# A change to a kernel

A Trainium2 kernel in raw Bass. Each change is traced through the code before it is run; then its result is given, and at the end why.

## The inputs

From the reference program:

~~~python
kernel_name = 'mk_audio_tower_d1_tok_audfeat256_r4_620835'
~~~

The reference program's inputs, by name, type and shape:

~~~text
x: float32 [128, 64, 750]
L0_tok_w: float32 [1, 64]
L0_tok_b: float32 [1]
L0_attn_Q: float32 [8, 32, 64]
L0_attn_K: float32 [8, 32, 64]
L0_attn_VO: float32 [8, 64, 64]
L0_ffn_hl_w: float32 [4, 16, 64]
L0_ffn_hl_b: float32 [4, 16]
L0_ffn_wq: float32 [4, 4, 16, 16]
L0_ffn_wk: float32 [4, 16, 16]
L0_ffn_wv: float32 [4, 16, 16]
L0_ffn_gate_w: float32 [4, 4, 64]
L0_ffn_gate_b: float32 [4, 4]
L0_ffn_ln_g: float32 [16]
L0_ffn_ln_b: float32 [16]
L0_ffn_fc1_w: float32 [16, 16]
L0_ffn_fc1_b: float32 [16]
L0_ffn_fc2_w: float32 [16, 16]
L0_ffn_fc2_b: float32 [16]
L0_ffn_fnorm_g: float32 [16]
L0_ffn_fnorm_b: float32 [16]
L0_ffn_fgate_w: float32 [4, 64]
~~~

## The kernel

This version passes the check below. Parts that the changes do not touch are left out, as marked.

~~~python
from contextlib import ExitStack
import concourse.bass as bass
from concourse import mybir
F32 = mybir.dt.float32
BF16 = mybir.dt.bfloat16
ALU = mybir.AluOpType
ACT = mybir.ActivationFunctionType
AX = mybir.AxisListType
NBATCH, NFEAT, NTIME = 128, 64, 750
KW = 8
NTOK = -(-NTIME // KW)
TP = 96
HEADS, RANK = 8, 32
NH, NE, HD = 4, 4, 16
# ... lines 15 to 21 stand in the diff
    return not isinstance(m, int) or 0 <= m < total
def bcast(ap, axis, n):
    ap = ap.unsqueeze(axis)
    shape = list(ap.shape)
    shape[axis] = n
    return ap.broadcast_to(shape)
def audio_tower(nc, x, tok_w, tok_b, attn_q, attn_k, attn_vo, hl_w, hl_b, wq, wk, wv, gate_w, gate_b,
                ln_g, ln_b, fc1_w, fc1_b, fc2_w, fc2_b, fnorm_g, fnorm_b, fgate_w, out):
    with ExitStack() as ctx:
        def sb(name, shape, dt=F32):
            return ctx.enter_context(nc.sbuf_tensor(name, shape, dt))
        def sem(name):
            return ctx.enter_context(nc.semaphore(name))
        psum = ctx.enter_context(nc.psum_tensor("psum", [128, 8, 512], F32))
        ident_w = sb("ident_w", [128, 128])
        ident = ident_w[:, :]
        neg_half = sb("neg_half", [128, 16])
        eps_c = sb("eps_c", [128, 16])
        tokb = sb("tokb", [128, 1])
        g_w = sb("g_w", [128, 2, 128])
        vo_w = sb("vo_w", [128, HEADS // 2, NFEAT])
# ... lines 43 to 48 stand in the diff
        pool_own = sem("pool_own")
        picked = sem("picked")
        consts_ready = sem("consts_ready")
        tok_loaded = sem("tok_loaded")
        attn_loaded = sem("attn_loaded")
        NPAIR = NBATCH // 2
        GP = 4
        NSLOT = 12
        GQ = GP // 2
        NCH = 6
        tw = sb("tw", [128, 62])
        pick = sb("pick", [128, 2, 32])
        tok_m = sb("tok_m", [128, 16])
        tok_mb = sb("tok_mb", [128, 16])
# ... lines 63 to 86 left out
        ln_bn = sb("ln_bn", [128, NJ, 6])
        ln_mv = sb("ln_mv", [128, NJ, 2])
        ln_ve = sb("ln_ve", [128, NJ])
        ln_rs = sb("ln_rs", [128, NJ])
        spot = sb("spot", [1, 1])
        xc = sb("xc", [128, NJ, NFEAT])
        xn = sb("xn", [128, 4, NJ, 2, NFEAT])
        xT = sb("xT", [128, 2, 4, TP])
        kp = sb("kp", [128, 2, 4, HP, TP])
        mx = sb("mx", [128, NT, 2, HP])
        pl = sb("pl", [128, NT, 2, HP])
        pr = sb("pr", [128, NT, 2, HP])
        pu = sb("pu", [128, NT, 2, HP, TP])
# ... lines 100 to 106 stand in the diff
        GC = NH * HD + NH + NH * NE
        gx = sb("gx", [128, NE, GC])
        gam = sb("gam", [128, 2, HD])
        bet = sb("bet", [128, 2, 2 * HD])
        fc1 = sb("fc1", [128, 128])
        fc2 = sb("fc2", [128, 96])
        wfg = sb("wfg", [128, NH, NFEAT])
        hm = sb("hm", [128, NJ, NH, NFEAT])
        causA = sb("causA", [128, 4, QB], BF16)
        causB = sb("causB", [128, NE, QB], BF16)
        l3_bn = sb("l3_bn", [128, NJ, 6])
        l3_mv = sb("l3_mv", [128, NJ, 2])
        l3_ve = sb("l3_ve", [128, NJ])
# ... lines 120 to 151 left out
        hxm = sb("hxm", [128, 256])
        ft = sb("ft", [128, NJ * NFEAT])
        fl = sb("fl", [128, NJ, NH])
        fe = sb("fe", [128, NJ, NH])
        fm = sb("fm", [128, NJ])
        fs = sb("fs", [128, NJ])
        fr = sb("fr", [128, NJ])
        ho = sb("ho", [128, 2, NJ * NFEAT])
        with ExitStack() as early:
            def first_use(name, shape):
                return early.enter_context(nc.sbuf_tensor(name, shape, F32))
            q_w = first_use("q_w", [RANK, HEADS, NFEAT])
            k_w = first_use("k_w", [RANK, HEADS, NFEAT])
# ... lines 165 to 172 stand in the diff
        ff_loaded = sem("ff_loaded")
        bias_in = sem("bias_in")
        tok_scored = sem("tok_scored")
        tok_shifted = sem("tok_shifted")
        tok_exped = sem("tok_exped")
        tok_normed = sem("tok_normed")
        tok_turned = sem("tok_turned")
        tok_ready = sem("tok_ready")
        g_made = sem("g_made")
        g_ready = sem("g_ready")
        w_split = sem("w_split")
        w_made = sem("w_made")
        w_read = sem("w_read")
        w_made2 = sem("w_made2")
        w_read2 = sem("w_read2")
        x_filled = sem("x_filled")
        x_scaled = sem("x_scaled")
# ... lines 190 to 285 left out
            return psum[:, bank:bank + NH, 0:NE * QB * (j + 1)].rearrange("p n (e u) -> p n e u", e=NE)
        def CT(bank):
            return psum[:, bank, :].rearrange("p (e c) -> p e c", e=NE)
        block = ctx.enter_context(nc.Block())
        @block.sync
        def _(sp):
            def load(n):
                for p in (2 * n, 2 * n + 1):
                    sp.dma_start(xs[:, p % NSLOT, 0:NTIME], x_pairs[p]).then_inc(x_loaded[p % NSLOT], 16)
            for n in range(4):
                load(n)
            sp.dma_start(q_w[:, :, :], attn_q.rearrange("h r d -> r h d")).then_inc(attn_loaded, 16)
            sp.dma_start(k_w[:, :, :], attn_k.rearrange("h r d -> r h d")).then_inc(attn_loaded, 16)
# ... lines 299 to 304 stand in the diff
                sp.dma_start(dst, src, allow_slow_non_contiguous=True).then_inc(ff_loaded, 16)
            sp.wait_ge(zeroed3, 6)
            for n in range(NH):
# ... lines 308 to 324 stand in the diff
            slow(gam[:, 0, :], ln_g.partition_broadcast(128))
            for i in range(2):
                slow(bet[:, 0, HD * i:HD * i + HD], ln_b.partition_broadcast(128))
            slow(gam[:, 1, :], fnorm_g.partition_broadcast(128))
            for i in range(2):
                slow(bet[:, 1, HD * i:HD * i + HD], fnorm_b.partition_broadcast(128))
            def move_v(p):
                sp.dma_start(vb[64:128, p, :, :, :], va[0:64, p, :, :, :]).then_inc(v_moved[p], 16)
                for n in range(1, NH):
                    sp.dma_start(vc[QB * n:QB * n + QB, p, :, :], va[0:QB, p, n, :, :]).then_inc(v_moved[p], 16)
            def store(g, p):
                quad = out[4 * g:4 * g + 4] if isinstance(g, int) else out[bass.ds(4 * g, 4)]
                for b in range(4 if g < NQUAD - 1 else 2):
                    sp.dma_start(quad[b, 0:2 * QB, :].rearrange("(j t) f -> t j f", j=2),
                                 ho[QB * b:QB * b + QB, p, 0:2 * NFEAT].rearrange("t (j f) -> t j f", j=2)).then_inc(out_done[p], 16)
                    sp.dma_start(quad[b, 2 * QB:NTOK, :],
                                 ho[QB * b:QB * b + NTOK - 2 * QB, p, 2 * NFEAT:3 * NFEAT]).then_inc(out_done[p], 16)
            def quad(q):
                for v in range(4):
                    g = 4 * q + v
                    if exists(g - 2, 26):
                        sp.wait_ge(x_filled, 3 * g - 3)
                        load(g - 2 + 6)
                    if exists(g - 4, NQUAD):
                        sp.wait_ge(f_vc, g - 3)
                        move_v(v % 2)
                    if exists(g - 10, NQUAD):
                        if exists(g - 10, TAIL):
                            sp.wait_ge(ho_made, 3 * g - 27)
                        if TAIL <= g - 10 < NQUAD:
                            sp.wait_ge(ho_made_late, 3 * g - 114)
                        store(g - 10, v % 2)
            for q in range(-1, 12):
                quad(q)
            for p in range(2):
# ... lines 360 to 377 stand in the diff
                pool.memset(pick[:, par, 16 * par:16 * par + 16], 1.0).then_inc(picked, 1)
            pool.wait_ge(picked, 2)
            for par in range(2):
                k = pick[:, par, 16 * par:16 * par + 16]
                pool.affine_select(out=k, in_=k, compare_op=ALU.is_ge, fill=0.0, base=0,
                                   pattern=[[-KW, 16]], channel_multiplier=1).then_inc(picked, 1)
            pool.wait_ge(picked, 4)
            for par in range(2):
                k = pick[:, par, 16 * par:16 * par + 16]
                pool.affine_select(out=k, in_=k, compare_op=ALU.is_ge, fill=0.0, base=KW - 1,
                                   pattern=[[KW, 16]], channel_multiplier=-1).then_inc(picked, 1)
            pool.memset(causA[:, :, :], 0.0).then_inc(causal_set, 1)
            pool.memset(causB[:, :, :], 0.0).then_inc(causal_set, 1)
# ... lines 391 to 398 left out
            def ln_power(g):
                pool.tensor_tensor(ln_ve[:, :], ln_mv[:, :, 1], eps_c[:, 12:12 + NJ], ALU.add).then_inc(ln_rstd, 1)
                pool.wait_ge(ln_rstd, 2 * g + 1)
                pool.tensor_tensor(ln_rs[:, :], ln_ve[:, :], neg_half[:, 0:NJ], ALU.pow).then_inc(ln_rstd, 1)
            def ln_apply(g, r):
                pool.tensor_tensor(xc[:, :, :], hj[:, g % HRING:g % HRING + 1, :].rearrange("p o (j f) -> p (o j) f", j=NJ), bcast(ln_mv[:, :, 0], 2, NFEAT),
                                   ALU.subtract).then_inc(ln_done, 1)
                pool.wait_ge(ln_done, 2 * g + 1)
                for a in range(2):
                    ins = pool.tensor_tensor(xn[:, r, :, a, :], xc[:, :, :], bcast(ln_rs[:, :], 2, NFEAT), ALU.mult)
                ins.then_inc(ln_done, 1)
            def norm_p(j):
                p = pu[:, j, :, :, 0:NTOK].rearrange("p a b u -> p (a b) u")
                pool.tensor_tensor(p, p, bcast(pr[:, j, :, :].rearrange("p a b -> p (a b)"), 2, NTOK),
                                   ALU.mult).then_inc(at_normed, 1)
            def power3(g):
                pool.tensor_tensor(l3_ve[:, :], l3_mv[:, :, 1], eps_c[:, 12:12 + NJ], ALU.add).then_inc(ln3_rstd, 1)
# ... lines 416 to 420 left out
            def gate_scale(p):
                pool.tensor_tensor(gn[:, :, :, :].rearrange("p j e (n x) -> p (j e) n x", n=NH),
                                   oc[:, p, :, :, 68:84].rearrange("p j e (n x) -> p (j e) n x", n=NH),
                                   bcast(r3[:, :, :, :].rearrange("p j e n -> p (j e) n"), 3, NE), ALU.mult).then_inc(g_scaled, 1)
            def gate_weight(g):
                pool.tensor_tensor(gw[:, :, :, :], ge[:, :, :, :].rearrange("p j n e -> p j e n"),
                                   bcast(gr[:, :, :], 2, NE), ALU.mult).then_inc(g_weight, 1)
# ... lines 428 to 430 left out
            def gate_mul(p):
                for j in range(NJ):
                    ins = pool.tensor_tensor(op[:, j, :, 0:NE].rearrange("p (n d) e -> p e n d", n=NH),
                                             oc[:, p, j, :, 0:64].rearrange("p e (n d) -> p e n d", n=NH),
                                             bcast(gw[:, j, :, :], 3, HD), ALU.mult)
                ins.then_inc(g_mul, 1)
            def norm_power(g, k, rstd):
                pool.tensor_tensor(st[:, k, 2, :], st[:, k, 1, :], eps_c[:, 0:NJ * NH], ALU.add).then_inc(rstd, 1)
                pool.wait_ge(rstd, 2 * g + 1)
                pool.tensor_tensor(st[:, k, 3, :], st[:, k, 2, :], neg_half[:, 0:NJ * NH], ALU.pow).then_inc(rstd, 1)
            def scale(k, mul):
                y = yc[:, k, :].rearrange("p (a d) -> p a d", d=HD)
                pool.tensor_tensor(y, y, bcast(st[:, k, 3, :], 2, HD), ALU.mult).then_inc(mul, 1)
            def norm_affine(g, k, done, order, dst):
                y = yc[:, k, :].rearrange("p (a d) -> p a d", d=HD)
                pool.tensor_tensor(y, y, bcast(gam[:, k, :], 1, NJ * NH), ALU.mult).then_inc(done, 1)
                pool.wait_ge(done, 2 * g + 1)
                y = yc[:, k, :].rearrange("p (" + order + " c) -> p " + order + " c", c=32, h=2)
                pool.tensor_tensor(dst, y,
                                   bcast(bcast(bet[:, k, :], 1, y.shape[2]), 1, y.shape[1]), ALU.add).then_inc(done, 1)
            def residual():
                z = ft[:, :].rearrange("p (h c) -> p h c", h=2)
                pool.tensor_tensor(z, z, fx[:, :, 0:96], ALU.add).then_inc(z_made, 1)
            def head_mul(p):
                pool.tensor_tensor(hm[:, :, :, :], bcast(fo[:, p, :].rearrange("p (j f) -> p j f", j=NJ), 2, NH), bcast(wfg[:, :, :], 1, NJ),
                                   ALU.mult).then_inc(hm_made, 1)
            def finish(g, p, half):
                pool.tensor_tensor(fe[:, :, :], fe[:, :, :], bcast(fr[:, :], 2, NH), ALU.mult).then_inc(ho_made, 1)
                pool.wait_ge(ho_made, 3 * g + 1)
                o = fo[:, p, :].rearrange("p (a d) -> p a d", d=HD)
                pool.tensor_tensor(o, o, bcast(fe[:, :, :].rearrange("p j n -> p (j n)"), 2, HD), ALU.mult).then_inc(ho_made, 1)
# ... lines 462 to 464 left out
                pool.tensor_tensor(ho[:, p, :], fo[:, p, :], hj[:, g % HRING, :], ALU.add).then_inc(ho_made, 1)
# ... lines 466 to 525 left out
        def _(pe):
            def turn(n, f, bank):
                for i in range(4):
                    pair, c = (f, i) if f < 2 else (i // 2, 4 + i % 2)
                    mm = pe.transpose(x_bank(bank)[:, 128 * i:128 * i + 128],
                                      xs[:, (2 * n + pair) % NSLOT, 128 * c:128 * c + 128], ident)
                mm.then_inc(x_filled, 1)
            def tok_score(n, bank):
                for h in range(GQ):
                    for p in (2 * h, 2 * h + 1):
                        slot = (2 * n + p) % NSLOT
                        pe.wait_ge(x_loaded[slot], 16 * ((2 * n + p) // NSLOT) + 16)
                        for c in range(4):
                            pe.matmul(tok_S(bank)[32 * c:32 * c + 32, :], tw[:, 30 - 2 * p:62 - 2 * p],
                                      xs[:, slot, 128 * c:128 * c + 128], start=(p == 0), stop=False)
                    i = 2 * GQ + h
                    for f in range(2):
                        slot = (2 * n + 2 * h + f) % NSLOT
                        for e in range(2):
                            k = 2 * f + e
                            mm = pe.matmul(tok_S(bank)[32 * k:32 * k + 32, :], tw[:, 30 - 2 * i:62 - 2 * i],
# ... lines 547 to 549 left out
                for par in range(2):
                    for b in range(4):
                        mm = pe.matmul(x_outj(bank)[32 * b:32 * b + 32, :].rearrange("p (j f) -> p j f", j=3), pick[:, par, :],
                                       xt[:, n % 2, b // 2, par::2, b % 2, :], start=(par == 0), stop=(par == 1))
                mm.then_inc(x_pooled, 1)
            def tok_turn(bank):
                pe.transpose(tok_P(bank), tok_e[:, :, :].rearrange("p w k -> p (w k)"), ident).then_inc(tok_turned, 1)
            def make_g(bank):
                pe.wait_ge(attn_loaded, 16 * 4)
                for half in range(2):
                    for i in range(2):
                        for par in range(2):
                            hd = 2 * (2 * i + half) + par
                            mm = pe.matmul(psum[64 * half:64 * half + 64, bank, 64 * (2 * i + par):64 * (2 * i + par) + 64],
# ... lines 564 to 570 stand in the diff
                        mm = pe.matmul(psum[0:HD, bank, c:c + HD], wk_s[:, n, :], wq_s[:, n, e, :], start=True, stop=True)
                mm.then_inc(w_made, 1)
# ... lines 573 to 589 stand in the diff
                    mm = pe.transpose(psum[:, bank, 128 * j:128 * j + 128], xn[:, r, j, :, :].rearrange("p a f -> p (a f)"), ident)
                mm.then_inc(at_turned, 1)
            def project(p, i, low, high):
                for half in range(2):
                    rows = slice(64 * half, 64 * half + 64)
                    mm = pe.matmul(psum[:, (low, high)[half], 0:4 * TP], g_w[rows, i, :], xT[rows, p, :, :].rearrange("p b t -> p (b t)"),
                                   start=True, stop=True)
                mm.then_inc(at_pa if i == 0 else at_pb, 1)
            def score(p, j, low, high):
                for b in range(4):
                    for par in range(2):
                        rows = slice(64 * par, 64 * par + 64)
                        mm = pe.matmul(psum[TB * b:TB * b + TB, (low, high)[par], 0:HP * NTOK],
# ... lines 603 to 619 left out
            def give_out(bank):
                for j in range(NT):
                    for half in range(2):
                        rows = slice(64 * half, 64 * half + 64)
                        mm = pe.matmul(psum[rows, bank, NFEAT * j:NFEAT * j + NFEAT], oT[rows, j, :, :].rearrange("p b t -> p (b t)"),
                                       ident[rows, 64 * half:64 * half + 64], start=True, stop=True)
                mm.then_inc(at_out, 1)
            def front_turn(bank):
                for j in range(NJ):
                    mm = pe.transpose(psum[:, bank, 128 * j:128 * j + 128], xn3[:, j, :, :].rearrange("p a f -> p (a f)"), ident)
# ... lines 630 to 633 left out
            def front_pair(k, low, high):
                front_k(0, wsx[:, :, :].rearrange("p n d -> p (n d)") if k == 0 else aq[:, 1, :, :].rearrange("p n d -> p (n d)"), low)
                front_k(1, aq[:, 0 if k == 0 else 2, :, :].rearrange("p n d -> p (n d)"), high).then_inc(f_ka if k == 0 else f_kb, 1)
            def front_last(low, high):
                front_k(0, aq[:, 3, :, :].rearrange("p n d -> p (n d)"), low)
                for b in range(4):
                    mm = pe.matmul(psum[0:TP, high, 64 * b:64 * b + 64], x3T[64:128, b, :],
                                   wtok[64:128, 0, :, :].rearrange("k n d -> k (n d)"), start=True, stop=True)
                mm.then_inc(f_kc, 1)
            def front_resid(bank):
                for b in range(4):
                    for j in range(NJ):
                        for n in range(NH):
                            c = NFEAT * j + HD * n
                            mm = pe.matmul(psum[QB * b:QB * b + QB, bank, c:c + HD], x3T[0:64, n, QB * j:QB * j + QB], wtok[0:64, 1, n, :],
# ... lines 649 to 664 left out
            def turn_p3(f, bank):
                j = ORDER[PT_J[f]]
                for e in range(NE):
                    if j == 2:
                        src, rows = pu3[2][:, e, f, :], TP
                    elif j == 1:
                        n, a = 2 * (f - 4) + e // 2, e % 2
                        src, rows = pu3[1][:, n, 2 * a:2 * a + 2, :].rearrange("p e u -> p (e u)"), 128
                    else:
                        src, rows = pu3[0][:, e, :, :].rearrange("p n u -> p (n u)"), 128
                    mm = pe.transpose(psum[0:rows, bank, 128 * e:128 * e + 128], src, ident)
# ... lines 676 to 701 left out
            def turn_rest(src, bank, done):
                for h in range(2):
                    mm = pe.transpose(psum[:, bank, 128 * h:128 * h + 128], src[:, h, :], ident)
# ... lines 705 to 711 left out
            def quad(q):
                for v in range(4):
# ... lines 714 to 724 left out
                    if exists(g - 4, NQUAD):
                        pe.wait_ge(c_guarded, 3 * g - 9)
                        if exists(g + 1, NQUAD):
                            pe.wait_ge(x_scaled, 3 * g + 5)
# ... lines 729 to 749 left out
                    if exists(g + 1, NQUAD):
# ... lines 751 to 756 left out
                        elif exists(g, NQUAD):
                            pe.wait_ge(x_scaled, 3 * g + 3)
# ... lines 759 to 768 left out
                    if exists(g - 3, NQUAD):
# ... lines 770 to 774 left out
                        else:
                            pe.wait_ge(x_scaled, 3 * g + 5)
# ... lines 777 to 795 left out
                    if exists(g + 1, NQUAD):
                        pe.wait_ge(x_scaled, 3 * g + 6)
# ... lines 798 to 876 left out
                    if exists(g + 2, NQUAD):
# ... lines 878 to 881 left out
                        elif exists(g + 1, NQUAD):
                            pe.wait_ge(x_scaled, 3 * g + 4)
# ... lines 884 to 896 left out
                    if exists(g - 1, NQUAD):
                        pe.wait_ge(at_oT, g)
                        give_out(4)
                    if exists(g - 2, NQUAD):
                        if exists(g, NQUAD):
                            pe.wait_ge(at_exped, 3 * g + 2)
                        else:
                            pe.wait_ge(t_made, g - 5)
                        if exists(g + 2, NQUAD):
                            pe.wait_ge(x_scaled, 3 * g + 7)
                        else:
                            pe.wait_ge(c_guarded, 3 * g - 8)
                        score3(v % 2, 0, 0)
                    if g - 1 == 0:
                        if exists(g - 1, NQUAD):
                            pe.wait_ge(w_split, 1)
                        make_w(3)
                    if exists(g + 1, NQUAD):
                        pe.wait_ge(ln_done, 2 * g + 4)
                        if exists(g - 1, NQUAD):
                            pe.wait_ge(at_added, g)
                        elif exists(g, NQUAD):
                            pe.wait_ge(at_xT, g + 1)
                        turn_x((v + 1) % 4, 4)
                    if exists(g - 3, NQUAD):
                        pe.wait_ge(c_guarded, 3 * g - 7)
                        turn_p3(5, 7)
                        if exists(g, NQUAD):
                            pe.wait_ge(at_exped, 3 * g + 3)
                        else:
                            pe.wait_ge(c_copied, 3 * g - 10)
                        turn_p3(4, 5)
# ... lines 929 to 956 left out
                            pe.wait_ge(p_copied, 7 * g - 17)
                        mix3((v + 1) % 2, 1, 4, 5)
                    if exists(g + 2, NQUAD):
                        if exists(g - 5, NQUAD):
                            pe.wait_ge(r1_fxc, g - 4)
                        elif exists(g - 3, NQUAD):
                            pe.wait_ge(p_copied, 7 * g - 15)
                        elif exists(g, NQUAD):
                            pe.wait_ge(at_exped, 3 * g + 1)
                        elif exists(g + 1, NQUAD):
                            pe.wait_ge(x_scaled, 3 * g + 5)
                        turn(g + 2, 0, 7)
            for q in range(-1, 12):
# ... lines 970 to 975 stand in the diff
                act.activation(tok_pT[:, n // GQ % 2, :], tok_P(bank), ACT.Copy).then_inc(tok_ready, 1)
            def store_h(n, bank):
                act.activation(hj[:, n % HRING, :], x_outj(bank), ACT.Copy).then_inc(h_pooled, 1)
            def copy_g(bank):
# ... lines 980 to 992 stand in the diff
            def copy_k(p, hp, bank):
                act.activation(kp[:, p, :, hp, :], psum[:, bank, 0:4 * TP].rearrange("p (b t) -> p b t", b=4),
                               ACT.Copy).then_inc(at_q, 1)
            def exp_s(j, low, high):
                for par in range(2):
                    for hp in range(HP):
                        ins = act.activation(pu[:, j, par, hp, 0:NTOK], psum[:, (low, high)[par], NTOK * hp:NTOK * hp + NTOK], ACT.Exp,
                                             bias=mx[:, j, par, hp:hp + 1], scale=-1.0, accum_out=pl[:, j, par, hp:hp + 1])
                ins.then_inc(at_exped, 1)
            def copy_cT(b, bank):
                act.activation(cT[:, :, :, b, :].rearrange("p h j t -> p j h t"),
                               psum[:, bank, 0:HP * TP].rearrange("p (j h t) -> p j h t", j=NT, h=HP), ACT.Copy).then_inc(
                    at_cT, 1)
            def copy_oT(bank):
                act.activation(oT[:, :, :, :].rearrange("p j b t -> p (j b t)"), psum[:, bank, 0:NT * 64], ACT.Copy).then_inc(at_oT, 1)
# ... lines 1008 to 1013 left out
            def front_xT(bank):
                act.activation(x3T[:, :, :].rearrange("p b (j t) -> p j b t", j=NJ),
                               psum[:, bank, 0:NJ * 128].rearrange("p (j b t) -> p j b t", j=NJ, b=4), ACT.Copy).then_inc(f_xT, 1)
            def front_sxT(p, bank):
                act.activation(sxT[:, p, :, :].rearrange("p j (b t) -> p j b t", b=4),
                               psum[:, bank, 0:NJ * 128].rearrange("p (b j t) -> p j b t", j=NJ, b=4), ACT.Copy).then_inc(f_sxT, 1)
            def front_kp(p, e, bank):
                act.activation(kp3[:, p, e, :, :].rearrange("p b t -> p (b t)"), psum[:, bank, 0:NJ * 128],
                               ACT.Copy).then_inc(f_kp, 1)
            def front_res(bank):
                act.activation(op[:, :, :, NE].rearrange("p j c -> p (j c)"), psum[:, bank, 0:NJ * NFEAT], ACT.Copy).then_inc(f_resid, 1)
            def front_vc(p, bank):
                act.activation(va[0:TP, p, :, :, 0:HD].rearrange("k n b d -> k b n d"),
                               psum[0:TP, bank, 0:256].rearrange("k (b n d) -> k b n d", b=4, n=NH), ACT.Copy).then_inc(f_vc, 1)
# ... lines 1028 to 1033 left out
            def copy_c(p, i, bank):
                act.activation(oc[:, p, ORDER[i], :, :].rearrange("p e c -> p (e c)"), psum[:, bank, 0:NE * GC],
                               ACT.Copy).then_inc(c_copied, 1)
            def copy_fxT(bank):
                act.activation(fxT[:, :], psum[:, bank, 0:256], ACT.Copy).then_inc(r1_fxc, 1)
# ... lines 1039 to 1178 left out
        def _(dve):
            def soft_tok(n, bank):
# ... lines 1181 to 1184 left out
                dve.tensor_scalar(tok_mb[:, :], tok_m[:, :], tokb[:, :], None, ALU.add).then_inc(tok_biased, 1)
                dve.wait_ge(tok_biased, G + 1)
                dve.scalar_tensor_tensor(out=tok_e[:, :, :], in0=s, scalar=tokb[:, :], in1=bcast(tok_mb[:, :], 2, KW),
                                         op0=ALU.add, op1=ALU.subtract).then_inc(tok_shifted, 1)
            def norm_tok(n):
                G = n // GQ
                dve.tensor_reduce(tok_l[:, :], tok_e[:, :, :], AX.X, ALU.add).then_inc(tok_summed, 1)
# ... lines 1192 to 1194 left out
                dve.tensor_tensor(tok_e[:, :, :], tok_e[:, :, :], bcast(tok_r[:, :], 2, KW), ALU.mult).then_inc(tok_normed, 1)
            def scale_x(n, f, bank):
                Q, pT_ = n % GQ, tok_pT[:, n // GQ % 2, :]
                i = 2 * Q + f if f < 2 else 2 * GQ + Q
                w = pT_.rearrange("p (k r) -> p k r", r=32)[:, :, 2 * i:2 * i + 2]
                if f < 2:
                    dve.tensor_tensor(xt[:, n % 2, f, 0:4, :, :], x_bank(bank).rearrange("p (k two f) -> p k two f", k=4, two=2),
                                      bcast(w, 3, NFEAT), ALU.mult).then_inc(x_scaled, 1)
                else:
                    w = pT_.rearrange("p (c e r) -> p c e r", c=2, r=32)[:, :, :, 2 * i:2 * i + 2]
                    for c in range(2):
                        ins = dve.tensor_tensor(xt[:, n % 2, c, 4:6, :, :],
                                                x_bank(bank)[:, 256 * c:256 * c + 256].rearrange("p (e two f) -> p e two f", e=2, two=2),
# ... lines 1208 to 1218 stand in the diff
            dve.memset(fc2[:, :], 0.0).then_inc(zeroed3, 1)
            dve.memset(aq[:, :, :, :], 0.0).then_inc(zeroed3, 1)
            dve.memset(wsx[:, :, :], 0.0).then_inc(zeroed3, 1)
            dve.memset(fx[:, :, 96:128], 0.0).then_inc(zeroed3, 1)
            dve.memset(va[:, :, :, :, HD:32], 1.0).then_inc(zeroed4, 1)
            dve.memset(xn3[:, :, :, 0:1], 1.0).then_inc(zeroed4, 1)
            dve.wait_ge(zeroed3, 6)
            dve.memset(wsx[0:1, :, HD:32], 1.0).then_inc(zeroed4, 1)
            dve.memset(wsx[NFEAT:NFEAT + 1, :, HD:32], 1.0).then_inc(zeroed4, 1)
            dve.memset(fx[:, :, 96:97], 1.0).then_inc(zeroed4, 1)
            dve.memset(fc1[96:97, 96:97], 1.0).then_inc(zeroed4, 1)
            dve.wait_ge(pool_own, 1)
# ... lines 1231 to 1237 stand in the diff
                                  -1.0 / HD, None, ALU.add).then_inc(gx_set, 1)
            dve.memset(pu[:, :, :, :, NTOK:TP], 0.0).then_inc(zeroed4, 1)
            dve.wait_ge(tok_loaded, 16 * 3)
            def ln_stats(g):
                for j in range(NJ):
                    ins = dve.bn_stats(ln_bn[:, j, :], hj[:, g % HRING:g % HRING + 1, NFEAT * j:NFEAT * j + NFEAT].rearrange("p o f -> p (o f)"))
                ins.then_inc(ln_stat, 1)
                dve.wait_ge(ln_stat, 2 * g + 1)
                dve.memset(spot[:, :], 0.0)
                for j in range(NJ):
                    ins = dve.bn_aggr(ln_mv[:, j, :], ln_bn[:, j, :])
                ins.then_inc(ln_stat, 1)
            def least(g, j, low, high):
# ... lines 1251 to 1259 left out
            def add_out(g, bank):
                r = hj[:, g % HRING:g % HRING + 1, :].rearrange("p o c -> p (o c)")
                dve.tensor_tensor(r, psum[:, bank, 0:NJ * NFEAT], r, ALU.add).then_inc(at_added, 1)
# ... lines 1263 to 1271 left out
            def soft(g, i, bank):
# ... lines 1273 to 1277 left out
                dve.tensor_tensor(p, S3(j, bank), bcast(mx3[:, i, :, :], 3, QB * (j + 1)),
                                  ALU.subtract).then_inc(shifted, 1)
            def guard(p, i, bank, high=None):
# ... lines 1281 to 1283 left out
                dve.scalar_tensor_tensor(out=ct3[:, i, :, :], in0=bcast(sxT[:, p, ORDER[i], :], 1, NE), scalar=0.0, in1=mixed,
# ... lines 1285 to 1288 left out
            def gate_shift(g):
                dve.tensor_reduce(gl[:, :, :], gn[:, :, :, :].rearrange("p j e c -> p j c e"), AX.X, ALU.add).then_inc(g_shifted, 1)
# ... lines 1291 to 1294 left out
                dve.tensor_tensor(l, l, bcast(gm[:, :], 2, NE), ALU.subtract).then_inc(g_shifted, 1)
            def gate_sum(g):
                dve.tensor_reduce(gs[:, :], ge[:, :, :, :].rearrange("p j n e -> p (j n) e"), AX.X, ALU.add).then_inc(g_inv, 1)
                dve.wait_ge(g_inv, 2 * g + 1)
                dve.reciprocal(gr[:, :, :].rearrange("p j n -> p (j n)"), gs[:, :]).then_inc(g_inv, 1)
            def centre(g):
                y = ft[:, :].rearrange("p (a d) -> p a d", d=HD)
                dve.tensor_reduce(st[:, 1, 0, :], y, AX.X, ALU.add).then_inc(z_cent, 1)
                dve.wait_ge(z_cent, 2 * g + 1)
                dve.scalar_tensor_tensor(out=yc[:, 1, :].rearrange("p (a d) -> p a d", d=HD), in0=bcast(st[:, 1, 0, :], 2, HD),
                                         scalar=-1.0 / HD, in1=y, op0=ALU.mult, op1=ALU.add).then_inc(z_cent, 1)
            def mix_experts(g):
                dve.tensor_reduce(yc[:, 0, :], op[:, :, :, :].rearrange("p j c e -> p (j c) e"), AX.X, ALU.add).then_inc(y_cent, 1)
            def variance(k, eps):
                dve.tensor_reduce(st[:, k, 1, :], ysq[:, k, :].rearrange("p (a d) -> p a d", d=HD), AX.X, ALU.add).then_inc(eps, 1)
            def norm_affine_late(g, k, done, order, dst):
                y = yc[:, k, :].rearrange("p (a d) -> p a d", d=HD)
                dve.tensor_tensor(y, y, bcast(gam[:, k, :], 1, NJ * NH), ALU.mult).then_inc(done, 1)
                dve.wait_ge(done, 2 * (g - TAIL) + 1)
                y = yc[:, k, :].rearrange("p (" + order + " c) -> p " + order + " c", c=32, h=2)
                dve.tensor_tensor(dst, y,
                                   bcast(bcast(bet[:, k, :], 1, y.shape[2]), 1, y.shape[1]), ALU.add).then_inc(done, 1)
            def residual_late():
                z = ft[:, :].rearrange("p (h c) -> p h c", h=2)
                dve.tensor_tensor(z, z, fx[:, :, 0:96], ALU.add).then_inc(z_made_late, 1)
            def head_mul_late(p):
                dve.tensor_tensor(hm[:, :, :, :], bcast(fo[:, p, :].rearrange("p (j f) -> p j f", j=NJ), 2, NH), bcast(wfg[:, :, :], 1, NJ),
                                   ALU.mult).then_inc(hm_made_late, 1)
            def finish_late(g, p, half):
                dve.tensor_tensor(fe[:, :, :], fe[:, :, :], bcast(fr[:, :], 2, NH), ALU.mult).then_inc(ho_made_late, 1)
                dve.wait_ge(ho_made_late, 3 * (g - TAIL) + 1)
                o = fo[:, p, :].rearrange("p (a d) -> p a d", d=HD)
                dve.tensor_tensor(o, o, bcast(fe[:, :, :].rearrange("p j n -> p (j n)"), 2, HD), ALU.mult).then_inc(ho_made_late, 1)
                dve.wait_ge(ho_made_late, 3 * (g - TAIL) + 2)
                dve.wait_ge(out_done[p], 8 * 16 * half)
                dve.tensor_tensor(ho[:, p, :], fo[:, p, :], hj[:, g % HRING, :], ALU.add).then_inc(ho_made_late, 1)
            def scale_late(k, mul):
                y = yc[:, k, :].rearrange("p (a d) -> p a d", d=HD)
                dve.tensor_tensor(y, y, bcast(st[:, k, 3, :], 2, HD), ALU.mult).then_inc(mul, 1)
# ... lines 1334 to 1340 left out
            def head_reduce():
                dve.tensor_reduce(fl[:, :, :], hm[:, :, :, :], AX.X, ALU.add).then_inc(fl_made, 1)
            def head_shift(g):
                dve.tensor_reduce(fm[:, :], fl[:, :, :], AX.X, ALU.max).then_inc(fl_shifted, 1)
                dve.wait_ge(fl_shifted, 2 * g + 1)
                dve.tensor_tensor(fl[:, :, :], fl[:, :, :], bcast(fm[:, :], 2, NH), ALU.subtract).then_inc(fl_shifted, 1)
            def head_sum(g):
                dve.tensor_reduce(fs[:, :], fe[:, :, :], AX.X, ALU.add).then_inc(fl_inv, 1)
                dve.wait_ge(fl_inv, 2 * g + 1)
                dve.reciprocal(fr[:, :], fs[:, :]).then_inc(fl_inv, 1)
            def quad(q):
                for v in range(4):
# ... lines 1353 to 1368 left out
                        dve.wait_ge(tok_scored, ((g + 2) // 2) + 1)
                        soft_tok(g + 2, 2)
                    if exists(g - 1, NQUAD):
                        dve.wait_ge(at_scored, 3 * g)
                        least(g - 1, 2, 5, 6)
                    if TAIL <= g - 6 < NQUAD:
                        dve.wait_ge(y_rstd, 2 * g - 10)
                        scale_late(0, y_mul_late)
                    if exists(g + 1, NQUAD):
                        dve.wait_ge(x_filled, 3 * g + 4)
                        dve.wait_ge(tok_ready, ((g + 1) // 2) + 1)
                        scale_x(g + 1, 2, 3)
                    if exists(g - 4, NQUAD):
# ... lines 1382 to 1388 stand in the diff
                    if exists(g - 1, NQUAD):
                        dve.wait_ge(at_exped, 3 * g - 1)
                        sums(g - 1, 1)
                    if exists(g - 2, NQUAD):
                        dve.wait_ge(at_added, g - 1)
                        stats3(g - 2)
                    if exists(g - 3, NQUAD):
                        dve.wait_ge(s_scored, 3 * g - 8)
                        soft(g - 3, 0, 0)
                    if TAIL <= g - 6 < NQUAD:
                        if TAIL <= g - 6 < NQUAD:
                            dve.wait_ge(y_mul_late, g - 34)
                        if TAIL <= g - 7 < NQUAD:
# ... lines 1402 to 1480 left out
                            dve.wait_ge(z_mul_late, g - 35)
                        if TAIL <= g - 9 < NQUAD:
                            dve.wait_ge(ho_made_late, 3 * g - 111)
                        norm_affine_late(g - 7, 1, fo_made_late, "h j", fo[:, (v + 1) % 2, :].rearrange("p (j h c) -> p h j c", j=NJ, h=2))
                    if exists(g - 3, NQUAD):
                        dve.wait_ge(p_mixed, 3 * g - 8)
                        guard((v + 1) % 2, 2, 3)
                    if exists(g, NQUAD):
                        dve.wait_ge(at_scored, 3 * g + 2)
                        least(g, 1, 0, 1)
                    if TAIL <= g - 6 < NQUAD:
                        dve.wait_ge(t_made, g - 5)
                        residual_late()
# ... lines 1494 to 1499 stand in the diff
                            dve.wait_ge(ho_made_late, 3 * g - 111)
                        head_sum(g - 8)
            for q in range(-1, 12):
                quad(q)
_INS = ["x", "L0_tok_w", "L0_tok_b", "L0_attn_Q", "L0_attn_K", "L0_attn_VO", "L0_ffn_hl_w", "L0_ffn_hl_b",
        "L0_ffn_wq", "L0_ffn_wk", "L0_ffn_wv", "L0_ffn_gate_w", "L0_ffn_gate_b", "L0_ffn_ln_g", "L0_ffn_ln_b",
        "L0_ffn_fc1_w", "L0_ffn_fc1_b", "L0_ffn_fc2_w", "L0_ffn_fc2_b", "L0_ffn_fnorm_g", "L0_ffn_fnorm_b",
        "L0_ffn_fgate_w"]
def kernel(**inputs):
    import numpy as np
    import concourse.bacc as bacc
    from concourse.bass_utils import run_bass_kernel_spmd
    nc = bacc.Bacc("TRN2", target_bir_lowering=False, num_devices=1)
# ... lines 1513 to 1521 left out
~~~

## The check

Each version is built for the chip and then run in the instruction-level simulator with its race detector on. The run must end, and the outputs must be finite and agree with the reference within bounds. A version can fail by a data race, a semaphore race, a deadlock, NaN or inf, wrong values, a read of memory that it has not written, or a refusal by the build. The simulator fills memory that was never written with NaN and refuses most reads of bytes that still belong to an earlier tile. The race detector takes semaphore waits and drains, with what follows from them, as order. Queue order serves between TensorE's matmuls and transposes, except in the row-tile case below; on another engine it does not order a compute instruction's write after an earlier compute instruction's read, whatever the distance. It also counts as data races, when nothing orders them, two engines on one PSUM bank and 32-partition quadrant, reads included; two matmuls from different row tiles of one tiling mode into one bank and quadrant; and two Pool instructions in which different Q7 cores both read or both write the same 16 partitions, the cores being counted from each operand's start partition. A wait on an engine's compute instruction covers its earlier compute instructions. Most reads of SBUF or PSUM bytes last written under another tensor's name are refused, padding included.

## Change 1, to the kernel above

~~~diff
--- before.py
+++ after.py
@@ -15,7 +15,8 @@
 QB = 32
 EPS_LN, EPS_FF = 1e-5, 1e-8
 MASKED = -1.0e30
-FF_LOADS = 16 * (6 * NH + 35)
+FF_LOADS = 16 * (5 * NH + 31)
+W_LOADS = 16 * (NH + 4)
 def positive(v):
     return not isinstance(v, int) or v > 0
 def exists(m, total):
@@ -43,6 +44,9 @@
         HRING = 10
         hj = sb("hj", [128, HRING, 3 * NFEAT])
         zeroed = sem("zeroed")
+        tw_zeroed = sem("tw_zeroed")
+        w_loaded = sem("w_loaded")
+        mw_set = sem("mw_set")
         zeroed2 = sem("zeroed2")
         zeroed3 = sem("zeroed3")
         zeroed4 = sem("zeroed4")
@@ -100,7 +104,6 @@
         pT = sb("pT", [128, NT, 2, HP, NT, TB])
         cT = sb("cT", [128, HP, NT, 4, TB])
         oT = sb("oT", [128, NT, 2, TB])
-        cen = sb("cen", [HD, HD])
         aq = sb("aq", [128, NE, NH, 32])
         wsx = sb("wsx", [128, NH, 32])
         wtok = sb("wtok", [128, 2, NH, HD])
@@ -165,8 +168,7 @@
             whl = first_use("whl", [HD, NH, NFEAT + 1])
             wq_s = first_use("wq_s", [HD, NH, NE, HD])
             wk_s = first_use("wk_s", [HD, NH, HD])
-            wvT = first_use("wvT", [HD, NH, HD])
-            m_s = first_use("m_s", [HD, NH, NE, HD])
+            mw = first_use("mw", [HD, NH, 112])
             whl2 = first_use("whl2", [HD, NH, 2, NFEAT])
         pu3 = [sb("pu3_0", [128, NE, NH, QB]), sb("pu3_1", [128, NH, NE, 2 * QB]), sb("pu3_2", [128, NE, NH, 3 * QB])]
         pT3 = [sb("pT3_0", [128, 1, NE, 4, QB]), sb("pT3_1", [128, 2, NE, 4, QB]), sb("pT3_2", [TP, NH, NE, 4, QB])]
@@ -299,6 +301,14 @@
             for par in range(2):
                 sp.dma_start(vo_w[64 * par:64 * par + 64, :, :],
                                attn_vo.rearrange("(hp par) d e -> par d hp e", par=2)[par]).then_inc(attn_loaded, 16)
+            def first(dst, src):
+                sp.dma_start(dst, src, allow_slow_non_contiguous=True).then_inc(w_loaded, 16)
+            first(whl[:, :, 0:NFEAT], hl_w.rearrange("n d h -> d n h"))
+            first(whl[:, :, NFEAT], hl_b.rearrange("n d -> d n"))
+            first(wq_s[:, :, :, :], wq.rearrange("n e o d -> o n e d"))
+            first(wk_s[:, :, :], wk.rearrange("n o d -> o n d"))
+            for n in range(NH):
+                first(mw[:, n, 64:80], wv[n].rearrange("o d -> d o"))
             for n in range(4, 6):
                 load(n)
             def slow(dst, src):
@@ -308,17 +318,12 @@
                 for e in range(NE):
                     slow(gx[32 * n:32 * n + HD, e, 68 + NE * n:68 + NE * n + NE],
                          gate_w[n, :, HD * e:HD * e + HD].rearrange("x d -> d x"))
-                slow(wvT[:, n, :], wv[n].rearrange("o d -> d o"))
             for k in range(2 * NJ):
                 rows = slice(HD * k, HD * k + HD)
                 slow(fc1[rows, rows], fc1_w.rearrange("o i -> i o"))
                 slow(fc2[rows, rows], fc2_w.rearrange("o i -> i o"))
                 slow(fc1[96:97, rows], fc1_b.rearrange("(o i) -> o i", o=1))
                 slow(fc2[96:97, rows], fc2_b.rearrange("(o i) -> o i", o=1))
-            slow(whl[:, :, 0:NFEAT], hl_w.rearrange("n d h -> d n h"))
-            slow(whl[:, :, NFEAT], hl_b.rearrange("n d -> d n"))
-            slow(wq_s[:, :, :, :], wq.rearrange("n e o d -> o n e d"))
-            slow(wk_s[:, :, :], wk.rearrange("n o d -> o n d"))
             for n in range(NH):
                 slow(gx[32 * n + HD:32 * n + HD + 1, 0, 68 + NE * n:68 + NE * n + NE], gate_b[n:n + 1, :])
             slow(wfg[:, :, :].rearrange("p n f -> p (n f)"), fgate_w.rearrange("n f -> (n f)").partition_broadcast(128))
@@ -360,18 +365,15 @@
                 sp.wait_ge(out_done[p], 8 * 16 * (NQUAD // 2))
         @block.gpsimd
         def _(pool):
+            pool.memset(tw[:, :], 0.0).then_inc(tw_zeroed, 1)
             pool.memset(ident_w[:, :], 0.0).then_inc(zeroed, 1)
             pool.memset(neg_half[:, :], -0.5).then_inc(zeroed, 1)
             pool.memset(minus[:, :], -1.0).then_inc(zeroed, 1)
             pool.memset(eps_c[:, 0:12], HD * EPS_FF).then_inc(zeroed, 1)
             pool.memset(eps_c[:, 12:16], EPS_LN).then_inc(zeroed, 1)
-            pool.memset(tw[:, :], 0.0).then_inc(zeroed, 1)
             pool.memset(pick[:, :, :], 0.0).then_inc(zeroed, 1)
             pool.memset(xs[:, :, NTIME:128 * NCH], 0.0).then_inc(zeroed, 1)
-            pool.wait_ge(zeroed, 8)
-            pool.dma_start(tw[0:NFEAT, 30:31], tok_w.rearrange("o f -> f o")).then_inc(tok_loaded, 16)
-            pool.dma_start(tw[NFEAT:128, 31:32], tok_w.rearrange("o f -> f o")).then_inc(tok_loaded, 16)
-            pool.dma_start(tokb[:, :], tok_b.partition_broadcast(128)).then_inc(tok_loaded, 16)
+            pool.wait_ge(zeroed, 7)
             pool.affine_select(out=ident, in_=ident, compare_op=ALU.not_equal, fill=1.0,
                                base=0, pattern=[[-1, 128]], channel_multiplier=1).then_inc(pool_own, 1)
             for par in range(2):
@@ -564,7 +566,7 @@
                                            k_w[:, hd, :], q_w[:, hd, :], start=True, stop=True)
                 mm.then_inc(g_made, 1)
             def make_w(bank):
-                pe.wait_ge(ff_loaded, FF_LOADS)
+                pe.wait_ge(w_loaded, W_LOADS)
                 for n in range(NH):
                     for e in range(NE):
                         c = HD * (NE * n + e)
@@ -573,17 +575,15 @@
             def make_w2(bank):
                 pe.wait_ge(causal_set, 10)
                 pe.wait_ge(gx_set, 2 * NE)
-                pe.wait_ge(bias_in, 1)
+                pe.wait_ge(mw_set, 2)
+                pe.wait_ge(ff_loaded, FF_LOADS)
                 for n in range(NH):
-                    w = whl2[:, n, :, :].rearrange("o a f -> o (a f)")
-                    pe.matmul(psum[:, bank, 64 * n:64 * n + 64], w, m_s[:, n, :, :].rearrange("p e d -> p (e d)"), start=True, stop=True)
-                    pe.matmul(psum[:, bank, 256 + HD * n:256 + HD * n + HD], w, wvT[:, n, :], start=True, stop=True)
-                    pe.matmul(psum[:, bank, 320 + HD * n:320 + HD * n + HD], w, cen[:, :], start=True, stop=True)
-                    mm = pe.matmul(psum[:, bank, 384 + HD * n:384 + HD * n + HD], w, ident[0:HD, 0:HD], start=True, stop=True)
+                    mm = pe.matmul(psum[:, bank, 112 * n:112 * n + 112], whl2[:, n, :, :].rearrange("o a f -> o (a f)"), mw[:, n, :],
+                                   start=True, stop=True)
                 mm.then_inc(w_made2, 1)
             pe.wait_ge(pool_own, 1)
             pe.wait_ge(picked, 6)
-            pe.wait_ge(zeroed, 8)
+            pe.wait_ge(zeroed, 7)
             pe.wait_ge(tok_loaded, 16 * 3)
             def turn_x(r, bank):
                 for j in range(NJ):
@@ -970,6 +970,10 @@
                 quad(q)
         @block.scalar
         def _(act):
+            act.dma_start(tokb[:, :], tok_b.partition_broadcast(128)).then_inc(tok_loaded, 16)
+            act.wait_ge(tw_zeroed, 1)
+            act.dma_start(tw[0:NFEAT, 30:31], tok_w.rearrange("o f -> f o")).then_inc(tok_loaded, 16)
+            act.dma_start(tw[NFEAT:128, 31:32], tok_w.rearrange("o f -> f o")).then_inc(tok_loaded, 16)
             def exp_tok():
                 act.activation(tok_e[:, :, :], tok_e[:, :, :], ACT.Exp).then_inc(tok_exped, 1)
             def copy_tok(n, bank):
@@ -980,13 +984,15 @@
                 act.activation(g_w[:, :, :].rearrange("p i c -> p (i c)"), psum[:, bank, 0:256], ACT.Copy,
                                scale=-float(NFEAT) ** -0.5).then_inc(g_ready, 1)
             def copy_m(bank):
-                act.activation(m_s[:, :, :, :].rearrange("p n e d -> p (n e d)"), psum[0:HD, bank, 0:256], ACT.Copy,
+                act.activation(mw[:, :, 0:64], psum[0:HD, bank, 0:256].rearrange("p (n c) -> p n c", n=NH), ACT.Copy,
                                scale=float(HD) ** 0.5).then_inc(w_read, 1)
             def copy_w(bank):
+                made = psum[:, bank, 0:448].rearrange("p (n c) -> p n c", n=NH)
                 act.activation(aq[:, :, :, 0:HD].rearrange("p e n d -> p n e d"),
-                               psum[:, bank, 0:256].rearrange("p (n e d) -> p n e d", n=NH, e=NE), ACT.Copy).then_inc(w_read2, 1)
-                act.activation(wtok[:, :, :, :].rearrange("p a n d -> p (a n d)"), psum[:, bank, 256:384], ACT.Copy).then_inc(w_read2, 1)
-                act.activation(wsx[:, :, 0:HD], psum[:, bank, 384:448].rearrange("p (n d) -> p n d", n=NH), ACT.Copy).then_inc(w_read2, 1)
+                               made[:, :, 0:64].rearrange("p n (e d) -> p n e d", e=NE), ACT.Copy).then_inc(w_read2, 1)
+                act.activation(wtok[:, :, :, :].rearrange("p a n d -> p n a d"),
+                               made[:, :, 64:96].rearrange("p n (a d) -> p n a d", a=2), ACT.Copy).then_inc(w_read2, 1)
+                act.activation(wsx[:, :, 0:HD], made[:, :, 96:112], ACT.Copy).then_inc(w_read2, 1)
             def copy_xT(p, bank):
                 act.activation(xT[:, p, :, :].rearrange("p b (j t) -> p j b t", j=NJ),
                                psum[:, bank, 0:4 * TP].rearrange("p (j b t) -> p j b t", j=NJ, b=4), ACT.Copy).then_inc(at_xT, 1)
@@ -1208,11 +1214,13 @@
                                                 bcast(w[:, c, :, :], 3, NFEAT), ALU.mult)
                     ins.then_inc(x_scaled, 1)
             def split_w():
-                dve.wait_ge(ff_loaded, FF_LOADS)
+                dve.wait_ge(w_loaded, W_LOADS)
                 for a in range(2):
                     dve.tensor_copy(whl2[:, :, a, 0], whl[:, :, NFEAT])
                     ins = dve.tensor_tensor(whl2[:, :, a, 1:NFEAT], whl[:, :, 1:NFEAT], bcast(whl[:, :, 0], 2, NFEAT - 1), ALU.subtract)
                 ins.then_inc(w_split, 1)
+            def scale_gam():
+                dve.wait_ge(ff_loaded, FF_LOADS)
                 dve.tensor_scalar(gam[:, :, :], gam[:, :, :], float(HD) ** 0.5, None, ALU.mult).then_inc(bias_in, 1)
             dve.memset(gx[:, :, :], 0.0).then_inc(zeroed3, 1)
             dve.memset(fc1[:, :], 0.0).then_inc(zeroed3, 1)
@@ -1231,7 +1239,8 @@
             heads = ident.rearrange("p (n c) -> p n c", n=NH)
             for e in range(NE):
                 dve.tensor_copy(gx[:, e, 64:68], heads[:, :, HD]).then_inc(gx_set, 1)
-            dve.tensor_scalar(cen[:, :], ident[0:HD, 0:HD], -1.0 / HD, None, ALU.add).then_inc(bias_in, 1)
+            dve.tensor_scalar(mw[:, :, 80:96], bcast(ident[0:HD, 0:HD], 1, NH), -1.0 / HD, None, ALU.add).then_inc(mw_set, 1)
+            dve.tensor_copy(mw[:, :, 96:112], bcast(ident[0:HD, 0:HD], 1, NH)).then_inc(mw_set, 1)
             for n in range(NH):
                 rows = slice(32 * n, 32 * n + HD)
                 dve.tensor_scalar(gx[rows, :, HD * n:HD * n + HD], bcast(ident[rows, 32 * n:32 * n + HD], 1, NE),
@@ -1382,7 +1391,7 @@
                         dve.wait_ge(p_mixed, 3 * g - 10)
                         guard(v % 2, 0, 7)
                     if g - 2 == 0:
-                        split_w()
+                        scale_gam()
                     if exists(g - 2, NQUAD):
                         dve.wait_ge(at_out, g - 1)
                         add_out(g - 2, 4)
@@ -1494,6 +1503,8 @@
                     if exists(g + 1, NQUAD):
                         dve.wait_ge(h_pooled, g + 2)
                         ln_stats(g + 1)
+                    if g + 1 == 0:
+                        split_w()
                     if exists(g - 8, NQUAD):
                         dve.wait_ge(fl_exped, g - 7)
                         if TAIL <= g - 9 < NQUAD:
~~~

### Trace

1. The hunks, in order.
 - FF_LOADS becomes 16*(5*NH+31), and W_LOADS = 16*(NH+4) is new.
 - New semaphores are tw_zeroed, w_loaded and mw_set.
 - `cen` goes. wvT and m_s become `mw` [16, 4, 112] in the early stack.
 - SP: `first` loads whl, wq_s, wk_s and mw[.., 64:80] ahead of loads 4 and 5. The matching `slow` lines go.
 - Pool: the tw memset comes first and signals tw_zeroed. The zeroed count is 7, and three DMAs leave the queue.
 - PE: make_w waits on w_loaded. make_w2 waits on mw_set and ff_loaded and runs one matmul per n. The startup wait is zeroed 7.
 - ACT: three tok DMAs arrive. copy_m writes mw, and copy_w reads a 448-column layout.
 - DVE: split_w waits on w_loaded and moves to g = -1. scale_gam stays at g = 2. mw[80:112] is filled early.

2. Load counts. The old value is 6*4+35 = 59 loads. The removed `slow` calls are 4 for wvT plus whl, its bias, wq and wk, 8 in all, which leaves 51. The new constant is 5*4+31 = 51. `first` runs 4 + NH = 8 times, and W_LOADS = 16*8 = 128. Both waits ask for the full total, so no partial count from concurrent DMAs can satisfy them early.

3. Can the w_loaded waits block? SP issues the eight DMAs before `sp.wait_ge(zeroed3, 6)` and after DMAs that need no wait. Their destinations are fresh early buffers. split_w at g = -1 therefore depends on no DVE result. Trips: q = -1 gives g = -4, -3, -2, -1, and `g + 1 == 0` holds only at v = 3, so w_split rises once to 1. PE waits for 1 at g = 1. No cycle arises.

4. zeroed and tw. The zeroed increments are ident_w, neg_half, minus, eps_c twice, pick and xs: 7, matching Pool and PE. Does PE read tw without an order after the memset? ACT does `act.wait_ge(tw_zeroed, 1)` before both tw DMAs, and PE does `pe.wait_ge(tok_loaded, 16 * 3)`. The full 48 includes those DMAs, so the memset precedes the read by that chain. DVE also waits for 48 before it reads tokb. The tokb DMA needs no memset, since it writes all 128 partitions.

5. Legality of the ACT DMAs. They are float32 copies without cast or accumulate, and the Trainium skill's DMA page allows plain copies on ACT. tok_w as "f o" has 64 partitions of one element each. The destinations tw[0:64, 30:31] and tw[64:128, 31:32] are disjoint.

6. Bytes of mw. Columns 0:64 come from copy_m, 64:80 from SP, 80:96 and 96:112 from the two DVE instructions. That covers all 112 columns with no overlap, so the writers need no order among themselves. The DVE inputs are ident[0:16, 0:16] broadcast to [16, 4, 16], read after `dve.wait_ge(pool_own, 1)`. The output slice is also [16, 4, 16] at partition 0.
 Before the matmul, PE has w_loaded from make_w and mw_set 2. The wait on w_read for copy_m stands in unprinted lines, as it did for m_s. copy_m reads PSUM columns 16*(4n+e), viewed as (n, 64), which is the order that mw[:, n, 0:64] expects.

7. The PSUM layout. Each n writes columns 112n to 112n+111, the last ending at 447, inside one bank of 512. K = 16, the stationary operand is [16, 128], and the output is 128 rows by 112. Each matmul has start=True and no accumulation follows, so clearing the bank's written bits harms nothing; the PSUM page says the data stay.
 For n = 2 the block starts at 224: m at 224:288, wv at 288:304, centring at 304:320, identity at 320:336. copy_w takes 0:64 as (e d), 64:96 as (a d) with a = 0 for wv and a = 1 for centring, and 96:112 for wsx. wtok [128, 2, NH, HD] viewed as p n a d puts wv in wtok[:, 0] and centring in wtok[:, 1], as the old columns 256:320 and 320:384 did. Each pattern has at most three free dims, and w_read2 keeps three increments.

8. Early memory under pu3. The early sizes per partition are q_w 2048, k_w 2048, whl 1040, wq_s 1024, wk_s 256, mw 1792 and whl2 2048: 10256 bytes. pu3 takes 2048+4096+6144 = 12288 over the same region.
 Can a pu3 write land before the last early read? soft(g-3, 0) first runs at g = 3 behind s_scored. Those scores need aq, which copy_w fills from make_w2. PE's reads of mw and whl2 therefore precede the pu3 writes. DVE's own reads of whl are covered by w_split, which PE waits on before that chain. Moving split_w earlier only lengthens the gap.

9. The ff_loaded wait. make_w no longer has it, but make_w2 does, and scale_gam waits for it before it touches gam. gx, fc1 and fc2 feed PE work on the front output, which follows make_w2. wfg and bet feed Pool work that depends on DVE results issued after scale_gam; gam's scaling keeps its old place at g = 2. SP issues all 51 loads before its quads, with only zeroed3 6 ahead of them, and DVE raises that at startup. This wait cannot close a cycle.

10. bias_in now rises once instead of twice. The only printed wait on it, for 1, is removed from make_w2. Its purpose was `cen`, and mw_set 2 replaces it. Whether an unprinted line waits for 2 cannot be read here. The same holds for a further zeroed 8 wait and for further uses of cen; nothing printed shows any.

11. Weighing. All counts agree, the new matmul layout matches its readers, and the moved waits still precede their readers. The riskiest new access is PE's read of mw, which has four writers on three queues. `pe.wait_ge(mw_set, 2)`, the w_loaded wait in make_w and the w_read chain close it. The remaining risk is an unprinted wait on bias_in or zeroed. The forecast is a pass.

Verdict before the run: it passes the check (chance of passing: 87 in 100).

### Result

The version failed with a data race.

~~~text
PsumBankConflict: PSUM bank conflict (core 0): DVE READ(psum) and the earlier PE WRITE(psum) both use PSUM bank 3, partitions 0-31, and nothing orders them: the earlier instruction is PE instruction #252 and engine DVE is only synchronized with PE instructions through #240.
Prior Instruction I-2922 :  PE Matmult out=[dt.float32@psum_set+1616:[[4096, 16], [1, 16]]] in=[dt.float32@wq_s_set+80:[[256, 16], [1, 16]], dt.float32@wk_s_set+16:[[64, 16], [1, 16]]] start_tensor_calc=True stop_tensor_calc=True tile_size=(32, 32) tile_position=(0, 0) 
Current Instruction I-17681 : DVE TensorTensor wait:S[tok_ready]>=2 out=[dt.float32@xt_set+2048:[[3072, 128], [1, 256]]] in=[dt.float32@psum_set+1536:[[4096, 128], [1, 256]], dt.float32@tok_pT_set+138:[[256, 128], [32, 2], [1, 2], [0, 64]]] op=AluOpType.mult 
~~~

## Trying a fix

The message sets the bank 3 read of scale_x against a matmul of make_w(3): its PSUM offset 1616 is 1536 plus 80, so n = 1, e = 1. PE runs make_w(3) at g = 1. The DVE wait tok_ready >= 2, with I-17681 reading bank 3, fits scale_x(3, 2, 3) at g = 2, which also waits for x_filled 10. The transposes for that read likely stand in left-out PE lines before make_w. Formerly split_w ran at DVE g = 2 after this scale_x, so PE's w_split wait also released bank 3. Moving split_w to g = -1 removed that order. PE must wait for the read itself: x_scaled 3 * 3 + 1 = 10, which is 3 * g + 7 at g = 1. The similar printed wait before score3 is skipped there, since g - 2 is negative. Waiting in PE keeps the early split and early loads.

~~~diff
--- before.py
+++ after.py
@@ -911,4 +911,5 @@
                         if exists(g - 1, NQUAD):
                             pe.wait_ge(w_split, 1)
+                            pe.wait_ge(x_scaled, 3 * g + 7)
                         make_w(3)
                     if exists(g + 1, NQUAD):
~~~

PE holds make_w(3) until scale_x(3, 2, 3) has finished, so bank 3 is neither shared nor overwritten early. The old w_split wait asked for a later DVE instruction at the same point, so the new wait should close no cycle. It also restores nearly all the DVE order that PE had gained from w_split. The remaining risk is a left-out wait on bias_in or zeroed with its old count, or a left-out access that leaned on the old ff_loaded order. Chance of passing: 88 in 100.

The patched version passed the check.

The run confirms that the added wait removes the conflict and that no left-out count blocks the kernel; the patched version was not run on a chip. It cures the fault and keeps the change, giving up only a start of `make_w(3)` before the read. The try placed the transposes in left-out lines, a guess marked likely. Returning `split_w()` to g = 2 would also restore the order, but undo its early start.

## Why change 1 failed

A wait on an engine's compute instruction covers its earlier compute instructions, by the check's rule. That alone protected bank 3 before the change: `split_w()` stood after the read in DVE's queue. A chip would be exposed too (not run): the Trainium skill's PSUM page says a TensorE write and a VectorE read on one bank and quadrant at once collide, and if `make_w` runs first it overwrites transposed columns DVE still needs.

The trace in hindsight. Step 3 tested the moved `split_w` only for blocking: "split_w at g = -1 therefore depends on no DVE result." Step 8 then closed with "Moving split_w earlier only lengthens the gap." Both treated `w_split` as a signal about the buffers of `split_w` (`whl` and `whl2`) alone and did not ask which earlier DVE reads it carried. Step 7 checked the columns of the new `make_w2` layout, but no step asked who still held bank 3 when `make_w(3)` began.

The printed order of DVE's quad was enough to raise the question: `scale_x(g + 1, 2, 3)` stands before the old `if g - 2 == 0:`. Step 11's "the moved waits still precede their readers" missed the write after an earlier read. Its ranking was wrong too: it named PE's read of `mw` as the riskiest access and an unprinted wait as the remaining risk, while the fault was `make_w`'s write to bank 3. The trace named no second fault, and the run of the patched version showed none.

To carry over. When a signalling instruction moves earlier in its engine's queue, list the reads and writes it used to follow. Check that each waiter's conflicting access to those bytes, and on another engine any access to the same PSUM bank and quadrant, is still ordered after them in some other way.
